# A change to a kernel

A Trainium2 kernel in raw Bass. Each change is traced through the code before it is run; then its result is given, and at the end why.

## The inputs

The reference program's inputs, by name, type and shape:

~~~text
x: float32 [16, 128, 256]
ctx_2048: float32 [16, 128, 256]
_lenS2: int32 [16]
mask_BxS2_bk0: bool [16, 128]
g_xattn: float32 [4]
g_ffn: float32 [4]
L0_ffn_w_gate_up: float32 [1408, 256]
L0_ffn_w_down: float32 [256, 704]
L1_xattn_decay: float32 []
L1_xattn_W_in: float32 [256, 256]
L1_xattn_b_in: float32 [256]
L1_xattn_W_out: float32 [256, 256]
L1_xattn_b_out: float32 [256]
L1_xattn_gamma: float32 [256]
L1_xattn_beta: float32 [256]
L1_ffn_factors: float32 [8, 256, 256]
L1_ffn_bias: float32 [256]
L2_ffn_gate_w: float32 [8, 256]
L2_ffn_w1: float32 [8, 128, 256]
L2_ffn_w2: float32 [8, 256, 128]
L2_ffn_w3: float32 [8, 128, 256]
L2_ffn_sw1: float32 [128, 256]
L2_ffn_sw2: float32 [256, 128]
L2_ffn_sw3: float32 [128, 256]
L3_xattn_w_q: float32 [256, 256]
L3_xattn_b_q: float32 [256]
L3_xattn_w_k: float32 [256, 256]
L3_xattn_b_k: float32 [256]
L3_xattn_w_v: float32 [256, 256]
L3_xattn_b_v: float32 [256]
L3_xattn_w_k_img: float32 [256, 256]
L3_xattn_b_k_img: float32 [256]
L3_xattn_w_v_img: float32 [256, 256]
L3_xattn_b_v_img: float32 [256]
L3_xattn_w_o: float32 [256, 256]
L3_xattn_b_o: float32 [256]
L3_xattn_g_q: float32 [256]
L3_xattn_g_k: float32 [256]
L3_xattn_g_k_img: float32 [256]
L3_ffn_Wr: float32 [256, 7]
L3_ffn_br: float32 [7]
L3_ffn_gate_bias: float32 [7]
L3_ffn_Wup: float32 [7, 256, 256]
L3_ffn_bup: float32 [7, 256]
L3_ffn_Wgate: float32 [7, 256, 256]
L3_ffn_bgate: float32 [7, 256]
L3_ffn_Wdown: float32 [7, 256, 256]
L3_ffn_bdown: float32 [7, 256]
L3_ffn_Wsu: float32 [256, 256]
L3_ffn_bsu: float32 [256]
L3_ffn_Wsg: float32 [256, 256]
L3_ffn_bsg: float32 [256]
L3_ffn_Wsd: float32 [256, 256]
L3_ffn_bsd: float32 [256]
~~~

## The kernel

This version passes the check below. Parts that the changes do not touch are left out, as marked.

~~~python
from contextlib import ExitStack
import numpy as np
import concourse.bass as bass
from concourse import mybir
F32 = mybir.dt.float32
BF16 = mybir.dt.bfloat16
U8 = mybir.dt.uint8
ALU = mybir.AluOpType
ACT = mybir.ActivationFunctionType
AX = mybir.AxisListType
P = 128
NT = 16
D = 256
# ... lines 14 to 16 left out
NC = 4
# ... lines 18 to 29 left out
RMS_EPS = 1e-6
N_BIAS = 5 * D + (E3 + 1) * D
def wait(eng, sem, value):
    if isinstance(value, int) and value <= 0:
        return
    eng.wait_ge(sem, value)
def carry(eng, count):
    eng.sem_inc(count, 1)
def tile_pairs(eng, body, peel=1):
    for i in range(peel):
        body(2 * i, i == 0, False)
    with eng.Fori(peel, NT // 2 - 1) as i:
        body(2 * i, False, False)
    body(NT - 2, False, True)
def build(nc, a, out):
    with ExitStack() as ctx:
        def sb(name, shape, dt=F32):
            return ctx.enter_context(nc.sbuf_tensor(name, shape, dt))
        made = {}
        def sem(name):
            if name not in made:
                made[name] = ctx.enter_context(nc.semaphore(name))
            return made[name]
        x = sb("x", [P, NT, D])
        ctx_rows = sb("ctx_rows", [P, NT, D])
        ctx_cols = sb("ctx_cols", [P, NT, 2, P])
        xt_all = sb("xt_all", [P, 2, NT * P])
        xn = sb("xn", [P, 2, D])
        xt = sb("xt", [P, 2, 2, P])
        st6 = sb("st6", [P, 2, 6])
# ... lines 60 to 66 stand in the diff
        anti = sb("anti", [P, P])
        lower = sb("lower", [P, 8, 8])
        exp_sel = sb("exp_sel", [3 * E2, E2, P], BF16)
        ones3 = sb("ones3", [35, P], BF16)
        consts = sb("consts", [P, 5])
# ... lines 72 to 74 left out
        probs = work[:, 0:4096].rearrange("p (s c n) -> p s c n", s=2, c=NC)
# ... lines 76 to 80 left out
        o_n = sb("o_n", [P, 2, D])
# ... lines 82 to 100 left out
        gam = sb("gam", [P, D])
        bet = sb("bet", [P, D])
# ... lines 103 to 156 left out
        wsel = w2d[:, 1, :].rearrange("p (t n) -> p t n", t=NT)
        summ_t = sb("summ_t", [P, 2, 2, NT])
        summ3 = sb("summ3", [P, 3, D], BF16)
# ... lines 160 to 166 stand in the diff
        rc_l2 = sb("rc_l2", [P, 2])
        sq = work[:, 1024:1024 + 4 * D].rearrange("p (u k d) -> p u k d", u=2, k=2)
        ss = sb("ss", [P, 2, 2])
        rms = sb("rms", [P, 2, 2])
        rms_e = sb("rms_e", [P, 2, 2])
        qk_n = tmp
        ps = ctx.enter_context(nc.psum_tensor("ps", [P, 8, 512], F32))
        TP = 6
# ... lines 175 to 177 left out
        kst = qt
        def bank(k, n=512, n0=0):
            return ps[:, k, n0:n]
        def bank_bf(k):
            return ps[:, k, :].bitcast(BF16)
        def cols(buf, t):
            return buf[:, :, bass.ds(t * P, P)]
        FRONT = {0: 0, 3: NT, 4: 2 * NT, 5: 3 * NT, 6: 4 * NT, 7: 5 * NT}
        USED = {L: ("front.tr", n) for L, n in FRONT.items()} | {1: ("qf.xround", 0), 2: ("mem.y", 0)}
        block = ctx.enter_context(nc.Block())
        def stage_attention(sp, A):
            t0n = 0 if A == 0 else NT
            kz = kz0 if A == 0 else kz3
            if A == 0:
                sp.wait_ge(sem("load.ctx"), 32)
                sp.wait_ge(sem("wt.tr"), 1)
            else:
                sp.wait_ge(sem("qkv.mm"), NT)
            sp.wait_ge(sem("stage.zero"), 1 if A == 0 else 2)
            def body(t0, first, last):
                for u in range(2):
                    t = t0 + u
                    if not first:
                        sp.wait_ge(sem("att.scored"), NC * (t0n + t - 1))
                        carry(sp, sem("carried.sp"))
                    sp.wait_ge(sem("front.out") if A == 0 else sem("qkv.out"), t + 1)
                    carry(sp, sem("carried.sp"))
                    sp.dma_start(qt[:, u], cols(xt_all, t)).then_inc(sem(f"att.q{u}"), 16)
                    for h in range(8):
                        sp.dma_start(kz[HD * h:HD * (h + 1), u, :, h, :], ctx_cols[HD * h:HD * (h + 1), t, :, :]
                                     ).then_inc(sem(f"att.k{u}"), 16)
            tile_pairs(sp, body)
        @block.sync
        def _(sp):
# ... lines 212 to 221 left out
            sp.dma_start(ctx_cols[:, :, :, :], a["ctx_cols"]).then_inc(sem("load.ctx"), 16)
# ... lines 223 to 234 left out
            sp.wait_ge(sem("att.scored"), NC * NT)
# ... lines 236 to 238 left out
            sp.wait_ge(sem("mask.add"), 1)
# ... lines 240 to 253 left out
                sp.wait_ge(sem("m3.added"), (E3 + 1) * (g + 1))
                sp.dma_start(outr[:, 4 * g:4 * g + 4, :], x[:, 4 * g:4 * g + 4, :]).then_inc(sem("stored"), 16)
            sp.wait_ge(sem("stored"), 16 * NG)
# ... lines 257 to 283 stand in the diff
                    if not (isinstance(t, int) and t == 0):
                        pool.wait_ge(sem("att.pv"), n0 + NC * (t + u - 1))
                    elif A == 3:
                        pool.wait_ge(sem("att.pv"), NC * NT)
                    if A == 3:
# ... lines 289 to 298 stand in the diff
            pool.wait_ge(sem("bias.part"), 1)
            TT(bias_res[:, 0], bias_src[:, :], bias_hml[:, 0], ALU.subtract).then_inc(sem("bias.part"), 1)
            pool.wait_ge(sem("bias.part"), 2)
            pool.tensor_copy(bias_hml[:, 1], bias_res[:, 0]).then_inc(sem("bias.part"), 1)
            pool.wait_ge(sem("bias.part"), 3)
# ... lines 304 to 310 stand in the diff
            pool.wait_ge(sem("load.fac"), 16)
            for r in range(1, 8):
                if r > 1:
                    pool.wait_ge(sem("mix.sum"), r - 1)
                TT(w_mix[:, :, :], fac[:, 0] if r == 1 else w_mix[:, :, :], fac[:, r], ALU.add).then_inc(sem("mix.sum"), 1)
# ... lines 316 to 371 stand in the diff
                for u in range(2):
                    act.wait_ge(sem("front.tr"), FRONT[L] + t + u + 1)
                    dst(t + u, u)
                    act.activation(dst(t + u, u), bank(TP + u, D).rearrange("p (j n) -> p j n", j=2),
                                   ACT.Copy).then_inc(sem("front.out"), 1)
            act.wait_ge(sem("load.const"), 16 * 9)
            act.activation(tg[:, :], gates[:, :], ACT.Tanh).then_inc(sem("tg"), 1)
            tile_pairs(act, lambda t, first, last: front(0, t, lambda tt, u: cols(xt_all, tt)))
            act.wait_ge(sem("wt.tr"), 1)
            for j in range(2):
                act.activation(w_gu[:, j, 0:1024], bank_bf(2 * j)[:, 0:1024], ACT.Copy)
                act.activation(w_gu[:, j, 1024:2 * I0], bank_bf(2 * j + 1)[:, 0:2 * I0 - 1024], ACT.Copy)
            act.activation(w_dn[:, 0:4], bank_bf(4)[:, :].rearrange("p (k n) -> p k n", k=4), ACT.Copy)
            act.activation(w_dn[:, 4], bank_bf(5)[:, 0:D], ACT.Copy)
            act.activation(w_dn[0:64, 5], bank_bf(5)[0:64, D:2 * D], ACT.Copy).then_inc(sem("wt.out"), 1)
            act.wait_ge(sem("ws.tr"), 1)
# ... lines 388 to 391 left out
            act.activation(s_dn, bank(3, D), ACT.Copy).then_inc(sem("ws.out"), 1)
            def attention(A):
                t0n = 0 if A == 0 else NT
                n0 = NC * t0n
                def exp(t, c, u):
                    act.wait_ge(sem("att.subbed"), n0 + NC * t + c + 1)
                    act.activation(probs[:, u, c, :], probs[:, u, c, :], ACT.Exp, scale=HD ** -0.5
                                   ).then_inc(sem("att.exped"), 1)
                def evac(t, c):
                    act.wait_ge(sem("att.tr"), n0 + NC * t + c + 1)
                    wait(act, sem("att.pv"), n0 + NC * t + c - 1)
                    act.activation(probs_t[:, c % 2], bank(4 + c % 2), ACT.Copy).then_inc(sem("att.evac"), 1)
                def o_evac(t):
                    act.wait_ge(sem("out3.tr"), t + 1)
                    wait(act, sem("out3.proj"), t)
                    act.activation(o_t[:, :, :], bank(7, D).rearrange("p (j n) -> p j n", j=2), ACT.Copy
                                   ).then_inc(sem("out3.out"), 1)
                def cols_evac(t):
                    act.wait_ge(sem("att.pv"), n0 + NC * (t + 1))
                    wait(act, sem("att.rows"), t0n + t)
                    act.activation(o_cols[:, :], bank(6), ACT.Copy).then_inc(sem("att.cols"), 1)
                exp(0, 0, 0)
                exp(0, 1, 0)
                def body(t0, first, last):
                    for u in range(2):
                        t = t0 + u
                        before = not (first and u == 0)
                        if before:
                            cols_evac(t - 1)
                        for c in range(NC):
                            if A == 3 and c == NC - 1 and before:
                                o_evac(t - 1)
                            evac(t, c)
                            if c < 2:
                                exp(t, c + 2, u)
                            elif not (last and u):
                                exp(t + 1, c - 2, 1 - u)
# ... lines 429 to 436 left out
            act.activation(summ[:, 0], ps[0:NT, 0, 0:D], ACT.Copy).then_inc(sem("mem.c_out"), 1)
# ... lines 438 to 441 left out
            def x_evac(t, u):
                act.wait_ge(sem("qf.xtr"), t + 1)
                wait(act, sem("qf.gu"), t - 1)
# ... lines 445 to 447 left out
            def ffn0(t0, first, last):
                for u in range(2):
# ... lines 450 to 452 left out
                    if not (last and u):
                        x_evac(t + 1, 1 - u)
                    act.wait_ge(sem("qf.hrs"), t + 1)
                    act.activation(gact[:, u], gact[:, u], ACT.Identity, scale=hsc[:, u, 2:3],
                                   bias=consts[:, 3:4]).then_inc(sem("qf.hround"), 1)
                    act.wait_ge(sem("qf.htr"), t + 1)
                    wait(act, sem("qf.down"), t)
                    act.activation(hqt[:, 0:5], bank_bf(4)[:, 0:640].rearrange("p (k n) -> p k n", k=5), ACT.Copy)
                    act.activation(hqt[0:64, 5], bank_bf(4)[0:64, 640:768], ACT.Copy).then_inc(sem("qf.hout"), 1)
            tile_pairs(act, ffn0)
            def front_ring(L):
# ... lines 464 to 472 stand in the diff
            tile_pairs(act, front_ring(3))
            def evac_l2(t):
                for u in range(2):
                    act.wait_ge(sem("l2.tr"), t + u + 1)
                    wait(act, sem("l2.pv"), t + u - 1)
                    act.activation(pt_l2[:, u], bank(2 + u, P), ACT.Copy).then_inc(sem("l2.evac"), 1)
            def attention2(t, first, last):
                front_ring(4)(t, first, last)
# ... lines 481 to 492 left out
            for q in range(2):
                act.wait_ge(sem("rt2.tr"), q + 1)
                act.activation(pe2_t[:, q * 1024:(q + 1) * 1024], bank_bf(1 + q)[0:3 * E2, :], ACT.Copy
                               ).then_inc(sem("rt2.tr_out"), 1)
            with act.Fori(0, NG) as g:
                for e in range(E2 + 1):
                    n = (E2 + 1) * g + e
                    if e < E2:
# ... lines 501 to 503 left out
                        act.activation(s_bc[:, e % 2], bank(6), ACT.Copy).then_inc(sem("m2.share_out"), 1)
# ... lines 505 to 509 left out
            def project(t, first, last):
                for u in range(2):
                    act.wait_ge(sem("front.tr"), FRONT[6] + t + u + 1)
                    wait(act, sem("qkv.mm"), t + u - 1)
                    act.activation(xt[:, u], bank(TP + u, D).rearrange("p (j n) -> p j n", j=2),
                                   ACT.Copy).then_inc(sem("front.out"), 1)
                if not first:
# ... lines 517 to 523 stand in the diff
            def qk_evac(t):
                for u in range(2):
                    act.wait_ge(sem("qkv.tr"), t + u + 1)
                    act.activation(cols(xt_all, t + u), bank(4 + u, D).rearrange("p (j n) -> p j n", j=2), ACT.Copy)
                    act.activation(ctx_cols[:, t + u, :, :], bank(4 + u, 2 * D, D).rearrange("p (j n) -> p j n", j=2),
                                   ACT.Copy).then_inc(sem("qkv.out"), 1)
            tile_pairs(act, project, peel=2)
            qk_evac(NT - 2)
            attention(3)
            tile_pairs(act, front_ring(7))
            act.wait_ge(sem("rt3.sub"), 1)
            act.activation(z3[:, :, :], z3[:, :, :], ACT.Exp).then_inc(sem("rt3.exp"), 1)
            with act.Fori(0, NG) as g:
                for s in range(E3 + 3):
# ... lines 538 to 545 left out
                    if 1 <= s < E3 + 2:
# ... lines 547 to 550 left out
                            act.wait_ge(sem("m3.down"), n - 1)
                        for j in range(2):
                            op = act.activation(g3[:, e % 2, j], bank(2 + j), ACT.Silu, bias=bga3[:, e, j:j + 1])
# ... lines 554 to 559 stand in the diff
                for u in range(2):
                    dve.bn_stats(st6[:, u], x[:, t + u, :]).then_inc(sem("bn"), 1)
                dve.wait_ge(sem("bn"), NT * L + t + 2)
# ... lines 563 to 571 stand in the diff
            def zero_stage(kz, n):
                dve.memset(kz[:, :, :, :, :], 0.0)
                dve.memset(vaug[:, :, :, :], 0.0).then_inc(sem("stage.v0"), 1)
# ... lines 575 to 579 left out
            for q in range(4):
                dve.wait_ge(sem(f"load.x{q}"), 16)
                for t in range(4 * q, 4 * q + 4, 2):
                    for u in range(2):
                        dve.bn_stats(st6[:, u], x[:, t + u, :]).then_inc(sem("bn"), 1)
# ... lines 585 to 593 stand in the diff
            dve.wait_ge(sem("dve.step"), 1)
            dve.tensor_scalar(wsc[:, 1], wsc[:, 0], 1.0 / QMAX, 1e-8, ALU.mult, ALU.max).then_inc(sem("dve.step"), 1)
            dve.wait_ge(sem("dve.step"), 2)
            dve.reciprocal(wsc[:, 2], wsc[:, 1]).then_inc(sem("dve.step"), 1)
            dve.wait_ge(sem("dve.step"), 3)
            for o in range(11):
                dve.tensor_scalar(wgu_raw[:, o], wgu_raw[:, o], wsc[:, 2, o:o + 1], MAGIC, ALU.mult, ALU.add)
            for o in range(2):
                op = dve.tensor_scalar(wdn_raw[:, o], wdn_raw[:, o], wsc[:, 2, 11 + o:12 + o], MAGIC, ALU.mult, ALU.add)
            op.then_inc(sem("dve.step"), 1)
            dve.wait_ge(sem("dve.step"), 4)
            dve.tensor_scalar(wq_gu, wgu_raw, -MAGIC, None, ALU.add)
            dve.tensor_scalar(wq_dn, wdn_raw, -MAGIC, None, ALU.add).then_inc(sem("wq.done"), 1)
            def attention(A):
                t0n = 0 if A == 0 else NT
                n0 = NC * t0n
                L = 0 if A == 0 else 6
                def chunks(t, u, after={}):
                    for c in range(NC + 1):
                        if c in after:
                            after[c]()
                        if c < NC:
                            dve.wait_ge(sem("att.scored"), n0 + NC * t + c + 1)
# ... lines 617 to 619 left out
                        if c:
                            b = c - 1
                            dve.wait_ge(sem("att.max"), n0 + NC * t + b + 1)
                            wait(dve, sem("att.tr"), n0 + NC * t + b - 7)
                            dve.tensor_tensor(probs[:, u, b, :].rearrange("p (h k) -> p h k", h=4),
                                              bank(b).rearrange("p (h k) -> p h k", h=4),
                                              row_max[:, u, 4 * b:4 * b + 4].unsqueeze(2).to_broadcast([P, 4, P]),
                                              ALU.subtract).then_inc(sem("att.subbed"), 1)
                def norm(t, u):
# ... lines 629 to 632 left out
                    if A == 3:
                        wait(dve, sem("out3.tr"), t - 1)
                    dve.tensor_tensor(o_n[:, u].rearrange("p (h d) -> p h d", h=H), o[:, :, 0:HD],
                                      rsum[:, :].unsqueeze(2).to_broadcast([P, H, HD]), ALU.mult
                                      ).then_inc(sem("att.normed"), 1)
                def add_out(t, u):
                    if A == 0:
                        dve.wait_ge(sem("att.normed"), t + 1)
# ... lines 641 to 645 left out
                if A == 0:
                    dve.wait_ge(sem("wt.tr"), 1)
                else:
                    dve.wait_ge(sem("qkv.mm"), NT)
                chunks(0, 0)
                def body(t0, first, last):
                    for u in range(2):
                        t = t0 + u
                        after = {}
                        if not (first and u == 0):
                            after = {2: lambda: norm(t - 1, 1 - u), (3 if A == 0 else NC): lambda: add_out(t - 1, 1 - u)}
                        if not (last and u):
                            chunks(t + 1, 1 - u, after)
                        else:
                            for step in after.values():
                                step()
                    if not first:
                        tile_stats(1 if A == 0 else 7, t0 - 2, sem(f"resid{L}"))
# ... lines 664 to 666 left out
                tile_stats(1 if A == 0 else 7, NT - 2, sem(f"resid{L}"))
            attention(0)
            dve.wait_ge(sem("dec.exp"), 1)
            dve.tensor_scalar(kdec[:, 2:3], kdec[:, 1:2], 1.0, None, ALU.add).then_inc(sem("dve.step"), 1)
# ... lines 671 to 674 left out
            dve.tensor_tensor_scan(rdec, kdec[:, 3:4].to_broadcast([P, P]), ones_row, 0.0,
                                   ALU.mult, ALU.add).then_inc(sem("dve.step"), 1)
# ... lines 677 to 680 left out
            dve.tensor_reduce(wcol[:, 0:1], rdec, AX.X, ALU.add).then_inc(sem("dve.step"), 1)
# ... lines 682 to 689 left out
            dve.tensor_tensor(summ[:, 2], ps[0:NT, 4, 0:D], b_out[:, :], ALU.add).then_inc(sem("mem.s"), 1)
# ... lines 691 to 694 left out
            dve.tensor_tensor(summ[:, 0], summ[:, 2], summ3[0:NT, 0], ALU.subtract).then_inc(sem("mem.s"), 1)
# ... lines 696 to 698 left out
            dve.tensor_tensor(summ[:, 1], summ[:, 0], summ3[0:NT, 1], ALU.subtract).then_inc(sem("mem.s"), 1)
# ... lines 700 to 702 left out
            dve.tensor_scalar(bet[:, :], bet[:, :], tg[:, 1:2], None, ALU.mult).then_inc(sem("dve.step"), 1)
            dve.wait_ge(sem("load.mask"), 16)
            dve.tensor_reduce(valid[:, :], mask_u8, AX.X, ALU.max).then_inc(sem("dve.step"), 1)
            dve.tensor_scalar(mask_bf, mask_u8[0:1], -1.0, -NEG, ALU.add, ALU.mult).then_inc(sem("mask.add"), 1)
            dve.wait_ge(sem("dve.step"), 12)
            dve.tensor_scalar(valid[:, :], valid[:, :], tg[:, 2:3], None, ALU.mult).then_inc(sem("mask.valid"), 1)
            def x_round(t, u):
                dve.wait_ge(sem("xn"), NT + t + 1)
# ... lines 711 to 718 left out
                dve.tensor_scalar(xq_r[:, u], xn[:, u], amax[:, u, 2:3], MAGIC, ALU.mult, ALU.add
                                  ).then_inc(sem("qf.xround"), 1)
                dve.wait_ge(sem("qf.xround"), t + 1)
                wait(dve, sem("qf.xtr"), t - 1)
                dve.tensor_scalar(xq[:, u], xq_r[:, u], -MAGIC, None, ALU.add).then_inc(sem("qf.xq"), 1)
# ... lines 724 to 741 left out
            def h_round(t, u):
                dve.wait_ge(sem("qf.hround"), t + 1)
                wait(dve, sem("qf.htr"), t - 1)
                dve.tensor_scalar(hq[:, u], gact[:, u], -MAGIC, None, ALU.add).then_inc(sem("qf.hq"), 1)
# ... lines 746 to 753 left out
            def ffn0(t0, first, last):
                for u in range(2):
# ... lines 756 to 759 left out
                    if not (last and u):
                        x_round(t + 1, 1 - u)
                    h_scale(t, u)
                    if u == 0 and not first:
                        tile_stats(2, t0 - 2, sem("resid1"))
                    h_round(t, u)
# ... lines 766 to 807 stand in the diff
                tile_stats(4, t, sem("resid3"))
            tile_pairs(dve, mixing)
            def out_l2(t):
# ... lines 811 to 813 left out
                for u in range(2):
                    dve.wait_ge(sem("l2.recip"), t + u + 1)
                    dve.tensor_tensor(rc_l2[:, u:u + 1], sc_l2[:, u, 3:4], valid[:, bass.ds(t + u, 1)],
                                      ALU.mult).then_inc(sem("l2.gate"), 1)
                for u in range(2):
                    dve.wait_ge(sem("l2.gate"), t + u + 1)
# ... lines 820 to 826 stand in the diff
                    dve.wait_ge(sem("main4"), t + u + 1)
                    dve.tensor_reduce(sc_l2[:, u, 0:1], bank(u, P), AX.X, ALU.max).then_inc(sem("l2.max"), 1)
                for u in range(2):
# ... lines 830 to 832 left out
            tile_pairs(dve, attention2)
            out_l2(NT - 2)
            def route(n, E, s):
                ra = rt_a[:, 0:NT * E * E].rearrange("p (t e j) -> p t e j", t=NT, e=E)
                rb = rt_b[:, 0:NT * E * E].rearrange("p (t e j) -> p t e j", t=NT, e=E)
                sj = s.unsqueeze(2).to_broadcast([P, NT, E, E])
                se = s.unsqueeze(3).to_broadcast([P, NT, E, E])
                lo = lower[:, 0:E, 0:E].unsqueeze(1).to_broadcast([P, NT, E, E])
# ... lines 841 to 843 left out
                dve.tensor_tensor(ra, ra, rb, ALU.subtract).then_inc(sem("dve.step"), 1)
                dve.wait_ge(sem("dve.step"), n + 2)
                dve.tensor_tensor(ra, ra, lo, ALU.mult).then_inc(sem("dve.step"), 1)
                dve.wait_ge(sem("dve.step"), n + 3)
                dve.tensor_tensor(ra, ra, rb, ALU.add).then_inc(sem("dve.step"), 1)
# ... lines 849 to 854 stand in the diff
                                     ).then_inc(sem("dve.step"), 1)
            dve.wait_ge(sem("dve.step"), 18)
            dve.tensor_copy(pe2_hml[:, :, 0], pe2[:, :, :]).then_inc(sem("dve.step"), 1)
            dve.wait_ge(sem("dve.step"), 19)
            dve.tensor_tensor(pe2[:, :, :], pe2[:, :, :], pe2_hml[:, :, 0], ALU.subtract).then_inc(sem("dve.step"), 1)
# ... lines 860 to 862 left out
            dve.tensor_tensor(pe2[:, :, :], pe2[:, :, :], pe2_hml[:, :, 1], ALU.subtract).then_inc(sem("dve.step"), 1)
            dve.wait_ge(sem("dve.step"), 22)
            dve.tensor_copy(pe2_hml[:, :, 2], pe2[:, :, :]).then_inc(sem("rt2.parts"), 1)
            with dve.Fori(0, NG) as g:
# ... lines 867 to 884 left out
                for v in range(2):
                    xv = x[:, bass.ds(4 * g + 2 * v, 2), :].rearrange("p t d -> p (t d)")
                    dve.scalar_tensor_tensor(xv, bank(4 + v), tg[:, 6:7], xv, ALU.mult, ALU.add
# ... lines 888 to 893 stand in the diff
                    dve.scalar_tensor_tensor(qk_n[:, u, 0], bank(2 * u, D), rms[:, u, 0:1], g3q, ALU.mult, ALU.mult)
                    dve.scalar_tensor_tensor(qk_n[:, u, 1], bank(2 * u + 1, D), rms[:, u, 1:2], g3k, ALU.mult,
                                             ALU.mult).then_inc(sem("qkv.normed"), 1)
# ... lines 897 to 904 stand in the diff
            gbb = br3[:, 1:2, :].to_broadcast([P, NT, E3])
            dve.tensor_tensor(lg3[:, :, :], bank(0, NT * E3).rearrange("p (t e) -> p t e", t=NT), brb, ALU.add
                              ).then_inc(sem("rt3.gate"), 1)
            dve.wait_ge(sem("rt3.gate"), 1)
            dve.tensor_tensor(p3[:, :, :], lg3[:, :, :], gbb, ALU.add).then_inc(sem("rt3.gate"), 1)
# ... lines 910 to 914 left out
            dve.tensor_scalar(p3[:, :, :], p3[:, :, :], -1.0, -NEG, ALU.add, ALU.mult).then_inc(sem("dve.step"), 1)
            dve.wait_ge(sem("dve.step"), 30)
            dve.tensor_tensor(z3[:, :, :], z3[:, :, :], p3[:, :, :], ALU.add).then_inc(sem("dve.step"), 1)
# ... lines 918 to 920 left out
            dve.tensor_tensor(z3[:, :, :], z3[:, :, :], mx3[:, 0].unsqueeze(2).to_broadcast([P, NT, E3]), ALU.subtract
                              ).then_inc(sem("rt3.sub"), 1)
            dve.wait_ge(sem("rt3.exp"), 1)
            dve.tensor_reduce(mx3[:, 1], z3[:, :, :], AX.X, ALU.add).then_inc(sem("dve.step"), 1)
# ... lines 925 to 952 left out
        def _(pe):
            mm = pe.matmul
            def front(L, t, u, guard):
                pe.wait_ge(sem("xn"), NT * L + t + 1)
                if isinstance(t, int) and t < 2:
                    guard(u)
                else:
                    pe.wait_ge(sem("front.out"), FRONT[L] + t - 1)
                for j in range(2):
                    op = pe.transpose(ps[:, TP + u, j * P:(j + 1) * P], xn[:, u, j * P:(j + 1) * P], ident[:, :])
                op.then_inc(sem("front.tr"), 1)
# ... lines 964 to 978 left out
            op.then_inc(sem("wt.tr"), 1)
# ... lines 980 to 983 left out
            op.then_inc(sem("ws.tr"), 1)
            def attention(A):
# ... lines 986 to 988 left out
                def scores(t, c, u):
# ... lines 990 to 992 left out
                    wait(pe, sem("att.subbed"), n0 + NC * t + c - 3)
# ... lines 994 to 998 left out
                def turn(t, c, u):
                    pe.wait_ge(sem("att.exped"), n0 + NC * t + c + 1)
                    wait(pe, sem("att.evac"), n0 + NC * t + c - 1)
# ... lines 1002 to 1036 left out
                def body(t0, first, last):
                    for u in range(2):
                        t = t0 + u
                        before = not (first and u == 0)
                        for c in range(NC):
                            turn(t, c, u)
                            if c:
                                values(t, c - 1, u)
                            if not (last and u):
                                scores(t + 1, c, 1 - u)
                            if c == 0 and before:
                                turn_rows(t - 1)
                            if A == 3 and c == 2 and before:
                                turn_out(t - 1, 1 - u)
                            if A == 3 and c == 3 and before:
                                project_out(t - 1)
                        values(t, NC - 1, u)
# ... lines 1054 to 1085 left out
            def gate_up(t, u):
                pe.wait_ge(sem("qf.xout"), t + 1)
                wait(pe, sem("qf.u"), t)
# ... lines 1089 to 1095 left out
            def ffn0(t0, first, last):
                for u in range(2):
# ... lines 1098 to 1102 left out
                    wait(pe, sem("qf.hout"), t)
# ... lines 1104 to 1108 left out
                    wait(pe, sem("qf.y"), t)
# ... lines 1110 to 1116 left out
            def summaries(t, first, last):
                for u in range(2):
                    wait(pe, sem("mem.y"), t + u - 1)
# ... lines 1120 to 1125 left out
            def mixing(t, first, last):
                for u in range(2):
                    front(3, t + u, u, lambda u: pe.wait_ge(sem("qf.y"), NT))
                for u in range(2):
                    pe.wait_ge(sem("front.out"), FRONT[3] + t + u + 1)
                    wait(pe, sem("resid3"), t + u - 1)
# ... lines 1132 to 1136 left out
            pe.wait_ge(sem("mask.add"), 1)
            pe.wait_ge(sem("resid3"), NT)
            def attend_l2(t):
                for u in range(2):
                    pe.wait_ge(sem("l2.exped"), t + u + 1)
                    wait(pe, sem("l2.evac"), t + u - 1)
                    pe.transpose(bank(2 + u, P), p_l2[:, u], ident[:, :]).then_inc(sem("l2.tr"), 1)
                for u in range(2):
                    pe.wait_ge(sem("l2.evac"), t + u + 1)
                    wait(pe, sem("resid4"), t + u - 1)
                    mm(bank(4 + u, D), pt_l2[:, u], ctx_rows[:, t + u, :], start=True, stop=True).then_inc(sem("l2.pv"), 1)
            def attention2(t, first, last):
                for u in range(2):
                    front(4, t + u, u, lambda u: pe.wait_ge(sem("front.out"), FRONT[3] + NT))
                if not first:
                    attend_l2(t - 2)
                for u in range(2):
                    pe.wait_ge(sem("front.out"), FRONT[4] + t + u + 1)
                    wait(pe, sem("l2.exped"), t + u - 1)
                    pe.wait_ge(sem("mask.add"), 1)
# ... lines 1157 to 1162 left out
            def router(L, E, wr):
                def body(t, first, last):
                    for u in range(2):
                        front(L, t + u, u, lambda u: pe.wait_ge(sem("front.out"), FRONT[L]))
                    for u in range(2):
                        pe.wait_ge(sem("front.out"), FRONT[L] + t + u + 1)
                        for j in range(2):
                            op = mm(ps[:, 0, bass.ds((t + u) * E, E)], xt[:, u, j, :], wr[:, j, :], start=(j == 0),
                                    stop=(j == 1))
                        op.then_inc(sem(f"main{L}"), 1)
                return body
            pe.wait_ge(sem("load.w2"), 16 * 7)
            tile_pairs(pe, router(5, E2, wr2))
            pe.wait_ge(sem("rt2.parts"), 1)
            pe.wait_ge(sem("resid4"), NT)
            for q in range(2):
                for t in range(8):
                    op = pe.transpose(bank_bf(1 + q)[0:3 * E2, t * P:(t + 1) * P],
# ... lines 1181 to 1187 stand in the diff
                    pe.wait_ge(sem("resid5"), NT // NG * g)
                if e >= 2:
                    pe.wait_ge(sem("m2.h"), (E2 + 1) * g + e - 1)
                if 0 < e < E2:
                    pe.wait_ge(sem("m2.share_out"), E2 * g + e)
                for w in range(2):
                    for j in range(2):
                        op = mm(bank(2 * w + u), w2u[:, j, e, w, :], xt_all[:, j, bass.ds(g * GN, GN)], start=(j == 0),
                                stop=(j == 1))
                        if e < E2 and w == 0 and j == 0:
                            mm(bank(6), exp_sel[:, e, :], pe2_t[:, bass.ds(g * GN, GN)], start=True, stop=True
# ... lines 1199 to 1214 left out
            def turn_qk(t):
                for u in range(2):
                    pe.wait_ge(sem("qkv.normed"), t + u + 1)
                    wait(pe, sem("qkv.out"), t + u - 1)
# ... lines 1219 to 1222 left out
                    op.then_inc(sem("qkv.tr"), 1)
            def project(t, first, last):
                for u in range(2):
                    front(6, t + u, u, lambda u: pe.wait_ge(sem("front.out"), FRONT[5] + NT))
                if not first:
                    turn_qk(t - 2)
                for u in range(2):
                    pe.wait_ge(sem("front.out"), FRONT[6] + t + u + 1)
                    pe.wait_ge(sem("qkv.k_in"), t + u + 1)
                    wait(pe, sem("qkv.normed"), t + u - 1)
                    wait(pe, sem("qkv.sq"), t + u - 1)
                    mm(bank(2 * u, D), ones3[32:35, :], b_q, start=True, stop=False)
                    for j in range(2):
                        mm(bank(2 * u, D), xt[:, u, j, :], w3q[:, j, :], start=False, stop=(j == 1))
                    mm(bank(2 * u + 1), ones3[32:35, :], b_kv, start=True, stop=False)
                    for j in range(2):
                        op = mm(bank(2 * u + 1), kst[:, u, j, :], w3kv[:, j, :], start=False, stop=(j == 1))
                    op.then_inc(sem("qkv.mm"), 1)
            tile_pairs(pe, project, peel=2)
            turn_qk(NT - 2)
            pe.wait_ge(sem("qkv.out"), NT)
            pe.wait_ge(sem("qkv.sq"), NT)
            pe.wait_ge(sem("front.out"), FRONT[6] + NT)
            attention(3)
            pe.wait_ge(sem("resid6"), NT)
# ... lines 1248 to 1254 stand in the diff
                for i in range(2):
                    for j in range(2):
                        op = mm(bank(i), w3f[:, 0, e, j, i * P:(i + 1) * P], xt_all[:, j, bass.ds(g * GN, GN)],
                                start=(j == 0), stop=(j == 1))
                op.then_inc(sem("m3.up"), 1)
            def gate3(g, e):
# ... lines 1261 to 1263 left out
                for i in range(2):
                    for j in range(2):
                        op = mm(bank(2 + i), w3f[:, 1, e, j, i * P:(i + 1) * P], u3[:, e % 2, j, :],
# ... lines 1267 to 1359 left out
~~~

## The check

Each version is built for the chip and then run in the instruction-level simulator with its race detector on. The run must end, and the outputs must be finite and agree with the reference within bounds. A version can fail by a data race, a semaphore race, a deadlock, NaN or inf, wrong values, a read of memory that it has not written, or a refusal by the build. The simulator fills memory that was never written with NaN and refuses most reads of bytes that still belong to an earlier tile.

## Change 1, to the kernel above

~~~diff
--- before.py
+++ after.py
@@ -60,7 +60,7 @@
         mv2 = sb("mv2", [P, 2, 2])
         mv = sb("mv", [P, NT, 2])
         var_eps = sb("var_eps", [P, 2])
-        rstd = sb("rstd", [P, 2])
+        rstd = sb("rstd", [P, NT])
         ident = sb("ident", [P, P])
         ident_bf = sb("ident_bf", [P, P], BF16)
         causal_bf = sb("causal_bf", [P, P], BF16)
@@ -160,7 +160,6 @@
         tmp = work[:, 0:1024].rearrange("p (a s d) -> p a s d", a=2, s=2)
         yb = tmp[:, 0]
         yst = sb("yst", [P, 2, 8])
-        yn = tmp[:, 1]
         p_l2 = probs_t[:, 0, 0:2 * P].rearrange("p (s n) -> p s n", s=2)
         pt_l2 = probs_t[:, 1, 0:2 * P].rearrange("p (s n) -> p s n", s=2)
         sc_l2 = sb("sc_l2", [P, 2, 4])
@@ -257,27 +256,32 @@
         @block.gpsimd
         def _(pool):
             TT = pool.tensor_tensor
-            def layernorm(L, t):
-                for u in range(2):
-                    pool.wait_ge(sem("stats"), NT * L + t + u + 1)
-                    TT(var_eps[:, u:u + 1], mv[:, t + u, 1:2], consts[:, 1:2], ALU.add).then_inc(sem("ln.var"), 1)
-                for u in range(2):
-                    pool.wait_ge(sem("ln.var"), NT * L + t + u + 1)
-                    TT(rstd[:, u:u + 1], var_eps[:, u:u + 1], consts[:, 0:1], ALU.pow).then_inc(sem("ln.rstd"), 1)
-                for u in range(2):
+            def deviations(L):
+                def body(t, first, last):
+                    pool.wait_ge(sem("stats"), NT * L + t + 2)
+                    if not (first and L == 0):
+                        pool.wait_ge(sem("ln.rstd"), NT * L + t)
+                    if first and L:
+                        pool.wait_ge(sem("xn"), NT * L)
+                    TT(var_eps[:, :], mv[:, bass.ds(t, 2), 1], consts[:, 1:2].to_broadcast([P, 2]), ALU.add
+                       ).then_inc(sem("ln.var"), 2)
+                    pool.wait_ge(sem("ln.var"), NT * L + t + 2)
+                    TT(rstd[:, bass.ds(t, 2)], var_eps[:, :], consts[:, 0:1].to_broadcast([P, 2]), ALU.pow
+                       ).then_inc(sem("ln.rstd"), 2)
+                tile_pairs(pool, body)
+            def layernorm1(t):
+                for u in range(2):
+                    pool.wait_ge(sem("ln.rstd"), NT + t + 2)
                     if isinstance(t, int) and t == 0:
-                        if L:
-                            pool.wait_ge(sem(USED[L - 1][0]), USED[L - 1][1] + NT - 1 + u)
+                        pool.wait_ge(sem("front.tr"), NT - 1 + u)
                     else:
-                        pool.wait_ge(sem(USED[L][0]), USED[L][1] + t + u - 1)
+                        pool.wait_ge(sem("qf.xround"), t + u - 1)
                     TT(xn[:, u], x[:, t + u, :], mv[:, t + u, 0:1].to_broadcast([P, D]),
                        ALU.subtract).then_inc(sem("ln.sub"), 1)
                 for u in range(2):
-                    pool.wait_ge(sem("ln.rstd"), NT * L + t + u + 1)
-                    pool.wait_ge(sem("ln.sub"), NT * L + t + u + 1)
-                    carry(pool, sem("carried.pool"))
-                    pool.tensor_scalar(xn[:, u], xn[:, u], rstd[:, u:u + 1], 1.0, ALU.mult,
-                                       ALU.mult).then_inc(sem("xn"), 1)
+                    pool.wait_ge(sem("ln.sub"), t + u + 1)
+                    TT(xn[:, u], xn[:, u], rstd[:, bass.ds(t + u, 1)].to_broadcast([P, D]),
+                       ALU.mult).then_inc(sem("xn"), 1)
             def stage_values(A, t):
                 n0 = 0 if A == 0 else NC * NT
                 for u in range(2):
@@ -289,10 +293,6 @@
                         pool.wait_ge(sem("qkv.sq"), t + u + 1)
                     pool.tensor_copy(vaug[:, u, :, 0:HD], ctx_rows[:, t + u, :].rearrange("p (h d) -> p h d", h=H)
                                      ).then_inc(sem("att.staged"), 1)
-            def to_all(L, t):
-                for u in range(2):
-                    pool.wait_ge(sem("front.out"), FRONT[L] + t + u + 1)
-                    pool.tensor_copy(cols(xt_all, t + u), xt[:, u]).then_inc(sem(f"front{L}.all"), 1)
             pool.wait_ge(sem("load.const"), 16 * 9)
             pool.wait_ge(sem("load.bias"), 16)
             pool.tensor_copy(bias_hml[:, 0], bias_src[:, :]).then_inc(sem("bias.part"), 1)
@@ -304,7 +304,7 @@
             TT(bias_res[:, 1], bias_res[:, 0], bias_hml[:, 1], ALU.subtract).then_inc(sem("bias.part"), 1)
             pool.wait_ge(sem("bias.part"), 4)
             pool.tensor_copy(bias_hml[:, 2], bias_res[:, 1]).then_inc(sem("bias.part"), 1)
-            tile_pairs(pool, lambda t, first, last: layernorm(0, t))
+            deviations(0)
             pool.wait_ge(sem("load.ctx"), 32)
             pool.wait_ge(sem("stage.zero"), 1)
             tile_pairs(pool, lambda t, first, last: stage_values(0, t))
@@ -316,56 +316,39 @@
             pool.wait_ge(sem("mix.sum"), 7)
             pool.tensor_scalar(w_mix[:, :, :], w_mix[:, :, :], 8.0 ** -0.5, 1.0, ALU.mult, ALU.mult
                                ).then_inc(sem("mix.sum"), 1)
-            tile_pairs(pool, lambda t, first, last: layernorm(1, t))
-            def second_norm(t):
-                for u in range(2):
-                    pool.wait_ge(sem("mem.aggr"), t + u + 1)
-                    TT(yst[:, u, 6:7], yst[:, u, 1:2], consts[:, 1:2], ALU.add).then_inc(sem("mem.var"), 1)
-                for u in range(2):
-                    pool.wait_ge(sem("mem.var"), t + u + 1)
-                    TT(yst[:, u, 7:8], yst[:, u, 6:7], consts[:, 0:1], ALU.pow).then_inc(sem("mem.rstd"), 1)
-                for u in range(2):
-                    wait(pool, sem("mem.scaled"), t + u - 1)
-                    TT(yn[:, u], yb[:, u], yst[:, u, 0:1].to_broadcast([P, D]), ALU.subtract).then_inc(sem("mem.sub"), 1)
-                for u in range(2):
-                    pool.wait_ge(sem("mem.rstd"), t + u + 1)
-                    pool.wait_ge(sem("mem.sub"), t + u + 1)
-                    carry(pool, sem("carried.pool"))
-                    pool.tensor_scalar(yn[:, u], yn[:, u], yst[:, u, 7:8], 1.0, ALU.mult, ALU.mult
-                                       ).then_inc(sem("mem.yn"), 1)
-            def memory_tiles(t, first, last):
-                layernorm(2, t)
-                second_norm(t)
-            tile_pairs(pool, memory_tiles)
-            tile_pairs(pool, lambda t, first, last: layernorm(3, t))
-            tile_pairs(pool, lambda t, first, last: layernorm(4, t))
-            def front_tiles(L):
-                def body(t, first, last):
-                    layernorm(L, t)
-                    to_all(L, t)
-                tile_pairs(pool, body)
-            front_tiles(5)
+            deviations(1)
+            tile_pairs(pool, lambda t, first, last: layernorm1(t))
+            def beta(t, first, last):
+                for u in range(2):
+                    pool.wait_ge(sem("xn"), 2 * NT + t + u + 1)
+                    TT(x[:, t + u, :], x[:, t + u, :], bet[:, :], ALU.add).then_inc(sem("mem.bet"), 1)
+                pool.wait_ge(sem("mem.aggr"), t + 2)
+                wait(pool, sem("resid2"), t)
+                TT(yst[:, :, 3], yst[:, :, 1], consts[:, 1:2].to_broadcast([P, 2]), ALU.add).then_inc(sem("mem.var"), 2)
+                pool.wait_ge(sem("mem.var"), t + 2)
+                TT(yst[:, :, 2], yst[:, :, 3], consts[:, 0:1].to_broadcast([P, 2]), ALU.pow).then_inc(sem("mem.rstd"), 2)
+            deviations(2)
+            pool.wait_ge(sem("dve.step"), 11)
+            tile_pairs(pool, beta)
+            for L in range(3, 7):
+                deviations(L)
+            def stage_k(t, first, last):
+                for u in range(2):
+                    wait(pool, sem("qkv.mm"), t + u - 1)
+                    pool.tensor_copy(kst[:, u], ctx_cols[:, t + u, :, :]).then_inc(sem("qkv.k_in"), 1)
             def project_tiles(t, first, last):
-                layernorm(6, t)
-                for u in range(2):
-                    wait(pool, sem("qkv.mm"), t + u - 1)
-                    if first and u == 0:
-                        pool.wait_ge(sem("att.tr"), NC * NT)
-                    pool.tensor_copy(kst[:, u], ctx_cols[:, t + u, :, :]).then_inc(sem("qkv.k_in"), 1)
-                for u in range(2):
-                    pool.wait_ge(sem("qkv.sq"), t + u + 1)
-                    TT(rms_e[:, u], ss[:, u], consts[:, 4:5].to_broadcast([P, 2]), ALU.mult).then_inc(sem("qkv.mean"), 1)
-                for u in range(2):
-                    pool.wait_ge(sem("qkv.mean"), t + u + 1)
-                    TT(rms_e[:, u], rms_e[:, u], consts[:, 2:3].to_broadcast([P, 2]), ALU.add).then_inc(sem("qkv.eps"), 1)
-                for u in range(2):
-                    pool.wait_ge(sem("qkv.eps"), t + u + 1)
-                    wait(pool, sem("qkv.normed"), t + u - 1)
-                    TT(rms[:, u], rms_e[:, u], consts[:, 0:1].to_broadcast([P, 2]), ALU.pow).then_inc(sem("qkv.rms"), 1)
+                if not last:
+                    stage_k(t + 2, False, last)
+                pool.wait_ge(sem("qkv.mean"), t + 2)
+                wait(pool, sem("qkv.normed"), t)
+                TT(rms[:, :, :], rms_e[:, :, :], consts[:, 0:1].unsqueeze(2).to_broadcast([P, 2, 2]), ALU.pow
+                   ).then_inc(sem("qkv.rms"), 2)
+            pool.wait_ge(sem("att.tr"), NC * NT)
+            stage_k(0, True, False)
             tile_pairs(pool, project_tiles)
             pool.wait_ge(sem("stage.zero"), 2)
             tile_pairs(pool, lambda t, first, last: stage_values(3, t))
-            front_tiles(7)
+            deviations(7)
         @block.scalar
         def _(act):
             def front(L, t, dst, bf=False):
@@ -464,9 +447,9 @@
                 def body(t, first, last):
                     for u in range(2):
                         act.wait_ge(sem("front.tr"), FRONT[L] + t + u + 1)
+                        if L in (5, 7):
+                            act.activation(cols(xt_all, t + u), bank(TP + u, D).rearrange("p (j n) -> p j n", j=2), ACT.Copy)
                         wait(act, sem(f"main{L}"), t + u - 1)
-                        if L in (5, 7):
-                            wait(act, sem(f"front{L}.all"), t + u - 1)
                         act.activation(xt[:, u], bank(TP + u, D).rearrange("p (j n) -> p j n", j=2),
                                        ACT.Copy).then_inc(sem("front.out"), 1)
                 return body
@@ -517,7 +500,7 @@
                     qk_evac(t - 2)
                 for u in range(2):
                     act.wait_ge(sem("qkv.mm"), t + u + 1)
-                    wait(act, sem("qkv.mean"), t + u - 1)
+                    wait(act, sem("qkv.rms"), t + u - 1)
                     act.activation(sq[:, u, 0], bank(2 * u, D), ACT.Square, accum_out=ss[:, u, 0:1])
                     act.activation(sq[:, u, 1], bank(2 * u + 1, D), ACT.Square, accum_out=ss[:, u, 1:2])
                     act.activation(ctx_rows[:, t + u, :], bank(2 * u + 1, 2 * D, D), ACT.Copy).then_inc(sem("qkv.sq"), 1)
@@ -554,6 +537,19 @@
                         op.then_inc(sem("m3.silu"), 1)
         @block.vector
         def _(dve):
+            def keep_stats(L, t):
+                dve.wait_ge(sem("bn.aggr"), NT * L + t + 2)
+                dve.tensor_copy(mv[:, bass.ds(t, 2), :], mv2[:, :, :]).then_inc(sem("stats"), 2)
+            def norm_x(L, t):
+                for u in range(2):
+                    dve.wait_ge(sem("ln.rstd"), NT * L + t + 2)
+                    if isinstance(t, int) and t == 0:
+                        if L:
+                            dve.wait_ge(sem(USED[L - 1][0]), USED[L - 1][1] + NT - 1 + u)
+                    else:
+                        dve.wait_ge(sem(USED[L][0]), USED[L][1] + t + u - 1)
+                    dve.tensor_scalar(xn[:, u], x[:, t + u, :], mv[:, t + u, 0:1], rstd[:, bass.ds(t + u, 1)],
+                                      ALU.subtract, ALU.mult).then_inc(sem("xn"), 1)
             def tile_stats(L, t, ready):
                 dve.wait_ge(ready, t + 2)
                 carry(dve, sem("carried.dve"))
@@ -563,9 +559,7 @@
                 carry(dve, sem("carried.dve"))
                 for u in range(2):
                     dve.bn_aggr(mv2[:, u], st6[:, u]).then_inc(sem("bn.aggr"), 1)
-                for u in range(2):
-                    dve.wait_ge(sem("bn.aggr"), NT * L + t + u + 1)
-                    dve.tensor_copy(mv[:, t + u, :], mv2[:, u]).then_inc(sem("stats"), 1)
+                keep_stats(L, t)
             def add_gated(L, t, in0, gate):
                 dve.scalar_tensor_tensor(x[:, t, :], in0, gate, x[:, t, :], ALU.mult, ALU.add
                                          ).then_inc(sem(f"resid{L}"), 1)
@@ -585,9 +579,8 @@
                     for u in range(2):
                         dve.wait_ge(sem("bn"), t + u + 1)
                         dve.bn_aggr(mv2[:, u], st6[:, u]).then_inc(sem("bn.aggr"), 1)
-                    for u in range(2):
-                        dve.wait_ge(sem("bn.aggr"), t + u + 1)
-                        dve.tensor_copy(mv[:, t + u, :], mv2[:, u]).then_inc(sem("stats"), 1)
+                    keep_stats(0, t)
+            tile_pairs(dve, lambda t, first, last: norm_x(0, t))
             dve.wait_ge(sem("load.ffn0"), 32)
             dve.tensor_reduce(wsc[:, 0, 0:11], wgu_raw, AX.X, ALU.max, apply_absolute_value=True)
             dve.tensor_reduce(wsc[:, 0, 11:13], wdn_raw, AX.X, ALU.max, apply_absolute_value=True).then_inc(sem("dve.step"), 1)
@@ -766,42 +759,38 @@
             tile_pairs(dve, ffn0)
             ffn0_out(NT - 1, 1)
             tile_stats(2, NT - 2, sem("resid1"))
-            def mem_in(t):
+            dve.wait_ge(sem("dve.step"), 12)
+            norm_x(2, 0)
+            def memory(t, first, last):
+                if not last:
+                    norm_x(2, t + 2)
                 for u in range(2):
                     dve.wait_ge(sem("mem.sum"), t + u + 1)
                     dve.wait_ge(sem("xn"), 2 * NT + t + u + 1)
-                    wait(dve, sem("mem.sub"), t + u - 1)
+                    wait(dve, sem("mem.scaled"), t + u - 1)
                     dve.tensor_tensor(yb[:, u], bank(u, D), xn[:, u], ALU.add).then_inc(sem("mem.y"), 1)
-                dve.wait_ge(sem("mem.y"), t + 1)
-                dve.bn_stats(st6[:, 0], yb[:, 0]).then_inc(sem("mem.bn"), 1)
-                dve.wait_ge(sem("mem.y"), t + 2)
-                dve.wait_ge(sem("mem.bn"), t + 1)
-                wait(dve, sem("mem.yn"), t)
-                dve.bn_stats(st6[:, 1], yb[:, 1]).then_inc(sem("mem.bn"), 1)
-                dve.bn_aggr(yst[:, 0, 0:2], st6[:, 0]).then_inc(sem("mem.aggr"), 1)
-            def mem_second(t):
-                dve.bn_aggr(yst[:, 1, 0:2], st6[:, 1]).then_inc(sem("mem.aggr"), 1)
-            def mem_out(t):
-                for u in range(2):
-                    dve.wait_ge(sem("mem.yn"), t + u + 1)
-                    dve.tensor_tensor(o_n[:, u], yn[:, u], gam[:, :], ALU.mult).then_inc(sem("mem.scaled"), 1)
+                for u in range(2):
+                    dve.wait_ge(sem("mem.y"), t + u + 1)
+                    dve.bn_stats(st6[:, u], yb[:, u]).then_inc(sem("mem.bn"), 1)
+                dve.wait_ge(sem("mem.bn"), t + 2)
+                carry(dve, sem("carried.dve"))
+                for u in range(2):
+                    dve.bn_aggr(yst[:, u, 0:2], st6[:, u]).then_inc(sem("mem.aggr"), 1)
+                for u in range(2):
+                    dve.wait_ge(sem("mem.aggr"), t + u + 1)
+                    dve.scalar_tensor_tensor(o_n[:, u], yb[:, u], yst[:, u, 0:1], gam[:, :], ALU.subtract, ALU.mult
+                                             ).then_inc(sem("mem.scaled"), 1)
                 for u in range(2):
                     dve.wait_ge(sem("mem.scaled"), t + u + 1)
-                    dve.wait_ge(sem("mem.bet"), t + u + 1)
-                    dve.tensor_tensor(x[:, t + u, :], x[:, t + u, :], o_n[:, u], ALU.add).then_inc(sem("resid2"), 1)
+                    dve.wait_ge(sem("mem.rstd"), t + 2)
+                    dve.scalar_tensor_tensor(x[:, t + u, :], o_n[:, u], yst[:, u, 2:3], x[:, t + u, :], ALU.mult, ALU.add
+                                             ).then_inc(sem("resid2"), 1)
                 tile_stats(3, t, sem("resid2"))
-            dve.wait_ge(sem("dve.step"), 12)
-            def memory(t, first, last):
-                mem_in(t)
-                dve.wait_ge(sem("mem.bn"), t + 2)
-                dve.tensor_tensor(x[:, t, :], x[:, t, :], bet[:, :], ALU.add)
-                mem_second(t)
-                dve.tensor_tensor(x[:, t + 1, :], x[:, t + 1, :], bet[:, :], ALU.add).then_inc(sem("mem.bet"), 2)
-                if not first:
-                    mem_out(t - 2)
             tile_pairs(dve, memory)
-            mem_out(NT - 2)
+            norm_x(3, 0)
             def mixing(t, first, last):
+                if not last:
+                    norm_x(3, t + 2)
                 for u in range(2):
                     dve.wait_ge(sem("main3"), t + u + 1)
                     add_gated(3, t + u, bank(4 + u, D), tg[:, 5:6])
@@ -820,7 +809,10 @@
                     dve.wait_ge(sem("l2.pv"), t + u + 1)
                     add_gated(4, t + u, bank(4 + u, D), rc_l2[:, u:u + 1])
                 tile_stats(5, t, sem("resid4"))
+            norm_x(4, 0)
             def attention2(t, first, last):
+                if not last:
+                    norm_x(4, t + 2)
                 if not first:
                     out_l2(t - 2)
                 for u in range(2):
@@ -849,6 +841,7 @@
                 dve.wait_ge(sem("dve.step"), n + 4)
                 dve.tensor_reduce(cnt[:, :, 0:E], ra, AX.X, ALU.add).then_inc(sem("dve.step"), 1)
                 dve.wait_ge(sem("dve.step"), n + 5)
+            tile_pairs(dve, lambda t, first, last: norm_x(5, t))
             dve.wait_ge(sem("rt2.sig"), 1)
             route(12, E2, sig[:, :, :])
             dve.scalar_tensor_tensor(pe2[:, :, :], cnt[:, :, :], 2.0, sig[:, :, :], ALU.is_lt, ALU.mult
@@ -888,6 +881,11 @@
                                              ).then_inc(sem("resid5"), 2)
                     tile_stats(6, 4 * g + 2 * v, sem("resid5"))
             def qk_norm(t, first, last):
+                if not last:
+                    norm_x(6, t + 2)
+                dve.wait_ge(sem("qkv.sq"), t + 2)
+                wait(dve, sem("qkv.rms"), t)
+                dve.tensor_scalar(rms_e[:, :, :], ss[:, :, :], 1.0 / D, RMS_EPS, ALU.mult, ALU.add).then_inc(sem("qkv.mean"), 2)
                 for u in range(2):
                     dve.wait_ge(sem("qkv.rms"), t + u + 1)
                     wait(dve, sem("qkv.tr"), t + u - 1)
@@ -897,8 +895,10 @@
             dve.wait_ge(sem("load.w3x"), 16 * 5)
             dve.wait_ge(sem("m2.down"), (E2 + 1) * NG)
             zero_stage(kz3, 2)
+            norm_x(6, 0)
             tile_pairs(dve, qk_norm)
             attention(3)
+            tile_pairs(dve, lambda t, first, last: norm_x(7, t))
             dve.wait_ge(sem("load.w2"), 16 * 7)
             dve.wait_ge(sem("main7"), NT)
             brb = br3[:, 0:1, :].to_broadcast([P, NT, E3])
@@ -1181,7 +1181,7 @@
                                       pe2_hml[:, 8 * q + t].rearrange("p k e -> p (k e)"), ident_bf[:, :])
                 op.then_inc(sem("rt2.tr"), 1)
             pe.wait_ge(sem("rt2.tr_out"), 2)
-            pe.wait_ge(sem("front5.all"), NT)
+            pe.wait_ge(sem("front.out"), FRONT[5] + NT)
             def up2(g, e):
                 u = e % 2
                 if e == 0:
@@ -1248,7 +1248,7 @@
             tile_pairs(pe, router(7, E3, wr3))
             pe.wait_ge(sem("load.w3f"), 48)
             pe.wait_ge(sem("rt3.gate"), 1)
-            pe.wait_ge(sem("front7.all"), NT)
+            pe.wait_ge(sem("front.out"), FRONT[7] + NT)
             def up3(g, e):
                 if e:
                     pe.wait_ge(sem("m3.u"), (E3 + 1) * g + e)
~~~

### Trace

**1. The hunks in order.**
- `rstd` grows from [P, 2] to [P, NT], and the `yn` view goes.
- Pool: `layernorm` becomes `deviations(L)` (`var_eps`, `rstd`, `ln.var`, `ln.rstd`) plus `layernorm1` (`xn`, `ln.sub`). `to_all` goes.
- Pool: `second_norm` becomes `beta` (`x`, `yst`, `mem.bet`, `mem.var`, `mem.rstd`). `stage_k` and one `pow` on `rms` replace the old projection work.
- Act: for L 5 and 7, `xt_all` is written directly. The `ss` guard moves to `qkv.rms`.
- DVE: adds `keep_stats` (`mv`, `stats`) and `norm_x` (`xn`, semaphore `xn`), rewrites `memory`, places `norm_x` for levels 0, 2, 3, 4, 5, 6 and 7, and forms `rms_e`.
- PE: two waits move from `front5.all` and `front7.all` to `front.out`.

**2. Level 0.** `keep_stats(0, t)` waits `bn.aggr` >= t + 2 and adds 2 to `stats`. Pool at t=0 waits `stats` >= 2, adds 2 to `ln.var`, waits for 2, then adds 2 to `ln.rstd`. At t=2 it waits `ln.rstd` >= 2 before `var_eps` is rewritten, and at t=14 for 14. DVE `norm_x(0, 0)` waits `ln.rstd` >= 2. At t=2, u=0 it waits `front.tr` >= 1, which PE supplies from the first `xn`, so slot 0 is free. PE gets its `xn` and Act drains the banks, with DVE needed for nothing else. The new loop before `load.ffn0` therefore makes progress. The operands are legal: both pointer scalars, `mv` and `rstd`, are F32 [P, 1] in SBUF, and the Trainium skill asks only that two such scalars share a dtype.

**3. Level 1.** `deviations(1)` first waits `xn` >= 16, so all level 0 readers of `rstd` are done. Its last trip waits `stats` >= 32, supplied by `tile_stats(1, NT - 2, ...)` at the end of DVE `attention(0)`. `layernorm1(0)` waits `ln.rstd` >= 18 and `front.tr` >= 15 + u. Is the `ln.sub` count off by NT? Level 0 no longer increments it, so 1 to 16 is right. At t=2 it waits `qf.xround` >= 1 + u. DVE raises `qf.xround` to t + 1 after waiting `xn` >= NT + t + 1, so Pool and DVE alternate through two slots without a cycle: slot u is freed by round t + u - 1, which of Pool's work in this loop needs only an earlier `xn`.

**4. Level 2 deviations and `bet`.** The first trip of `deviations(2)` waits `xn` >= 32, and its last waits `stats` >= 48, given after `ffn0`. Is `dve.step` >= 11 the scaled `bet`? The `valid` reduction follows it and is the one waited for as 12, so `bet` is 11 and the number fits.

**5. DVE into `memory`.** `norm_x(2, 0)` has t an int 0 and L = 2, so it waits `USED[1]`, which is `qf.xround` >= 15 + u. That is met. Semaphore `xn` goes to 34, with slots 0 and 1 filled for tiles 0 and 1.

**6. First trip of `memory`, t=0, `last` False.** Its first lines are:
`if not last:` / `norm_x(2, t + 2)`.
Inside, t is 2 and u is 0. `ln.rstd` >= 32 + 4 = 36 is met by Pool. Since t is not 0, the branch is
`dve.wait_ge(sem(USED[L][0]), USED[L][1] + t + u - 1)`.
`USED` is built from `FRONT` and then `{1: ("qf.xround", 0), 2: ("mem.y", 0)}`, and the diff leaves it alone. DVE therefore waits `mem.y` >= 0 + 2 + 0 - 1 = 1.

**7. Who can raise `mem.y` to 1?** The increment is on
`dve.tensor_tensor(yb[:, u], bank(u, D), xn[:, u], ALU.add).then_inc(sem("mem.y"), 1)`,
which stands after `norm_x(2, t + 2)` in the same body on the same queue. The old increment, in `mem_in`, is removed. `mem.y` has not been raised before this trip. PE only waits on it: `wait(pe, sem("mem.y"), t + u - 1)`. Could an omitted part raise it? The name counts the `yb` sums, and every visible use elsewhere is a wait. An increment elsewhere would also break the meaning of those waits. The Trainium skill (PSUM page) describes the VectorE queue as strict FIFO, so the add cannot pass the blocked wait.

**8. Why this level alone differs.** Earlier, Pool ran `layernorm(2, 2)` and waited for `mem.y` while DVE performed the adds on another queue. Now the reader that frees `xn[:, 0]` and the writer that refills it share DVE, with the refill placed first. For levels 3, 4 and 6, `USED` gives `front.tr`, raised by PE transposes that need only `xn` and earlier Act evacuations. `norm_x(3, 2)` waits for `front.tr` >= NT + 1, which PE gives after `norm_x(3, 0)`. The same prefetch shape is sound there.

**9. Rest of `memory`, on paper.** `yst[:, :, 2]` and `[:, :, 3]` are guarded by `resid2` >= t. (yb - mean) * gam, times rstd, plus x + bet is the right formula. `mem.bet` has no printed waiter now, but `mem.rstd` is raised by a later Pool instruction, and each Q7 core works in order. `yb[:, 0]` is overwritten at t=2 only after `mem.scaled` >= 1. None of this is reached.

**10. Projection and routers, briefly.** `stage_k(0)` raises `qkv.k_in` to 2 ahead of PE. `project_tiles(0)` stages tiles 2 and 3 behind `qkv.mm` >= 1 and 2. Act writes `xt_all` before `xt` in queue order, and the increment is on the second copy, so `front.out` covers both. `rms_e` is rewritten only after `qkv.rms` >= t. No earlier fault appears here.

**11. Weighing.** Levels 0 and 1 run through with closed counts. The block at step 6 depends on no timing: DVE waits for `mem.y` >= 1 while `mem.y` is 0 and its only printed increment is behind that wait. Pool `beta`, PE and Act then stop for lack of DVE. The forecast is a deadlock at the first trip of `memory`, found by the build or by the simulator.

Verdict before the run: it deadlocks (chance of passing: 3 in 100).

### Result

The version deadlocked.

~~~text
DeadlockException: Deadlock detected!
simulate(): machine quiescent with 8 timeline(s) still parked — deadlock:
  Core 0: DVE waits for an instruction of its own.
  The program has branches, so an instruction said to be still to come may never run.
  Core 0: DVE is stuck at I-2948 (TensorScalarPtr, kernel.py:551): mem.y (Sem230) is 0 and must be >= 1. DVE I-2954 (TensorTensor, kernel.py:771) would add 1, but comes 4 instructions after this wait, on the same engine; 5 more instructions would add to it.
  Core 0: PL is stuck at I-796 (EventSemaphore, just before kernel.py:327): mem.aggr (Sem145) is 0 and must be >= 2. DVE I-2964 (BNStatsAggregate, kernel.py:778) would add 1, but comes 10 instructions after I-2948, where DVE is stuck; 5 more instructions would add to it.
  Core 0: ACT is stuck at I-1473 (Activation, kernel.py:453): front.tr (Sem140) is 16 and must be >= 17. PE I-5358 (Matmult, kernel.py:962) would add 1, but comes 19 instructions after I-7135, where PE is stuck; 33 more instructions would add to it.
  Core 0: SP is stuck at I-311 (EventSemaphore, just before kernel.py:204): qkv.mm (Sem130) is 0 and must be >= 16. PE I-5911 (Matmult, kernel.py:1239) would add 1, but comes 342 instructions after I-7135, where PE is stuck; 7 more instructions would add to it.
  Core 0: PE is stuck at I-7135 (FusedRegOps, just before kernel.py:1121): mem.y (Sem230) is 0 and must be >= 1. DVE I-2954 (TensorTensor, kernel.py:771) would add 1, but comes 4 instructions after I-2948, where DVE is 
~~~

## Trying a fix

Steps 6 and 7 found this fault: the DVE line has `mem.y` at 0 against 1, the wait in `norm_x(2, 2)`, with the `yb` add 4 instructions later. The refill must follow both `yb` adds, which read and free the two `xn` slots.

~~~diff
--- before.py
+++ after.py
@@ -763,6 +763,4 @@
             norm_x(2, 0)
             def memory(t, first, last):
-                if not last:
-                    norm_x(2, t + 2)
                 for u in range(2):
                     dve.wait_ge(sem("mem.sum"), t + u + 1)
@@ -770,4 +768,6 @@
                     wait(dve, sem("mem.scaled"), t + u - 1)
                     dve.tensor_tensor(yb[:, u], bank(u, D), xn[:, u], ALU.add).then_inc(sem("mem.y"), 1)
+                if not last:
+                    norm_x(2, t + 2)
                 for u in range(2):
                     dve.wait_ge(sem("mem.y"), t + u + 1)
~~~

After the two adds `mem.y` is t + 2, and `norm_x(2, t + 2)` asks for t + 1 and t + 2, so both waits close and no slot is refilled before it is read. No count changes, and the last trip still skips the refill. What remains is a fault the deadlock hid: `mem.bet` has no printed waiter, so the x update leans on Pool order through `mem.rstd`, and the reworked levels 3 to 7 have not run. Their printed counts close, so a pass is likely. Chance of passing: 77 in 100.

The patched version passed the check.

The run confirms the cure: the deadlock is gone and levels 2 to 7 complete within bounds, though the patched version was not run on a chip. Tiles t + 2 and t + 3 are now normalised after the `yb` adds of tiles t and t + 1, still one trip ahead of their own. The slot guard stays. The missing `mem.bet` wait was not a fault, as the text before the run called it: DVE waits for `mem.rstd`, which a Pool instruction behind both `bet` adds raises, and each Q7 core works on its own partitions in order. No other printed level needs the move.

## Why change 1 failed

The rule is the order of the code on one queue, with the Trainium skill's PSUM page stating that the VectorE queue is strict FIFO: a wait cannot be met by an increment behind it. Before change 1, `layernorm` refilled `xn` on Pool, so its `mem.y` wait did not hold back the DVE adds. A chip would hang too (not run), since no other engine raises `mem.y`.

The trace in hindsight. The forecast was right, by the true cause. Steps 6 and 7 decided it, and step 8 rightly set level 2 apart: the patched version keeps the early call in `mixing`, `attention2` and `qk_norm`, and passed.

Step 9 ends with "None of this is reached", which is false in part. `norm_x(2, 0)` had raised `xn` to 34, so Pool passed the waits for 33 and 34 in the first trip of `beta` and issued both `bet` adds. The message shows Pool stuck after them, at `mem.aggr` >= 2.

Step 8 is right that those levels are sound, but its "need only `xn` and earlier Act evacuations" is too narrow. The first transposes of level 3 also wait for `qf.y` >= NT, and later ones stand on PE's queue behind matmuls that wait for `resid3`, which DVE raised in earlier trips.

Step 7 inferred from the semaphore's name that no omitted part raises it; the message settles this, naming I-2954 and 5 more, the six adds of three printed bodies. Step 4 placed `bet` at 11 partly on left-out lines. Step 11 left open who finds the cycle: it was the simulator.

To carry over. When a refill of a ring buffer moves onto the engine that frees its slots, and is placed a trip ahead, compute the guard value, from the first trip on, and check the increments that reach it. Those made by that engine must stand earlier in its queue, and those made by other engines must need nothing that stands behind the wait. Do this per level where a table such as `USED` picks the semaphore.
